# A change to a kernel

A Trainium2 kernel in Tile for eight cores. Each change is traced through the code before it is run; then its result is given, and at the end why.

## The inputs

From the reference program:

~~~python
kernel_name = 'mk_xattn_seq_d1_seqx_r4_04629a'
~~~

The reference program's inputs, by name, type and shape, before any split over the cores:

~~~text
x: bfloat16 [4, 1024, 256]
ctx_1024: bfloat16 [4, 77, 256]
L0_xattn_sa_ln_g: bfloat16 [256]
L0_xattn_sa_ln_b: bfloat16 [256]
L0_xattn_sa_in_w: bfloat16 [768, 256]
L0_xattn_sa_in_b: bfloat16 [768]
L0_xattn_sa_out_w: bfloat16 [256, 256]
L0_xattn_sa_out_b: bfloat16 [256]
L0_xattn_ca_q_ln_g: bfloat16 [256]
L0_xattn_ca_q_ln_b: bfloat16 [256]
L0_xattn_ca_kv_ln_g: bfloat16 [256]
L0_xattn_ca_kv_ln_b: bfloat16 [256]
L0_xattn_ca_in_w: bfloat16 [768, 256]
L0_xattn_ca_in_b: bfloat16 [768]
L0_xattn_ca_out_w: bfloat16 [256, 256]
L0_xattn_ca_out_b: bfloat16 [256]
L0_xattn_moe_ln_g: bfloat16 [256]
L0_xattn_moe_ln_b: bfloat16 [256]
L0_xattn_router_w: bfloat16 [8, 256]
L0_xattn_router_b: bfloat16 [8]
L0_xattn_e_fc1_w: bfloat16 [8, 1024, 256]
L0_xattn_e_fc1_b: bfloat16 [8, 1024]
L0_xattn_e_fc2_w: bfloat16 [8, 256, 1024]
L0_xattn_e_fc2_b: bfloat16 [8, 256]
~~~

## The kernel

This version passes the check below.

~~~python
import concourse.bass as bass
import concourse.tile as tile
from concourse import mybir
from concourse.masks import make_identity
BF = mybir.dt.bfloat16
F32 = mybir.dt.float32
U32 = mybir.dt.uint32
ACT = mybir.ActivationFunctionType
ALU = mybir.AluOpType
AX = mybir.AxisListType
P = 128
D = 256
S = 1024
OWN = 512
H = 16
NE = 8
FF = 1024
KC = 77
PRE = "L0_xattn_"
def input_shard_spec():
    b = ("core_a", "core_b")
    return {"x": (b, None, None), "ctx_1024": (b, None, None)}
def kernel(tc, ins, outs):
    nc = tc.nc
    w = {k[len(PRE):]: v for k, v in ins.items() if k.startswith(PRE)}
    with (
        tc.sbuf_pool(name="const", bufs=1) as cp,
        tc.sbuf_pool(name="work", bufs=2) as wp,
        tc.psum_pool(name="psum", bufs=1) as pp,
    ):
        Kernel(nc, tc, ins, w, outs[0], cp, wp, pp).run()
class SaUnit:
    def __init__(self, k, t, hq, kc):
        self.k, self.t, self.hq, self.kc = k, t, hq, kc
    def scores(self):
        k, kc = self.k, self.kc
        self.sc = k.big()
        for b in range(2):
            k.nc.tensor.matmul(self.sc[:, b, :].rearrange("p (h q) -> p h q", h=4), k.kT[:, self.hq, kc * P:(kc + 1) * P],
                               k.qM[:, self.hq, 4 * b:4 * b + 4, self.t * P:(self.t + 1) * P], start=True, stop=True)
    def exp(self):
        self.ex = self.k.wp.tile([P, 2, 512], BF, name="ex", tag="ex", bufs=4)
        self.k.nc.scalar.activation(self.ex[:], self.sc[:], ACT.Exp, scale=0.25)
    def av(self):
        k, kc, hq = self.k, self.kc, self.hq
        e = self.ex[:].rearrange("p a b -> p (a b)")
        if kc == 0:
            k.sa_acc = k.acc((P, 8, 32))
            k.nc.tensor.matmul(k.sa_acc[:].rearrange("p a b -> p (a b)"), k.zero[0:1, 0:P], k.zero[0:1, 0:256], start=True, stop=False)
        for h in range(8):
            k.nc.tensor.matmul(k.sa_acc[:, h, 0:17], e[:, h * P:(h + 1) * P], k.V[:, kc, hq * 8 + h, :], start=False, stop=kc == 7 and h == 7)
        if kc == 7:
            k.normalize(0, self.t, hq, k.sa_acc, k.a_tok)
            if hq == 1:
                k.side.append(k.chain(self.t))
class CaUnit:
    def __init__(self, k, t, hq, q2T):
        self.k, self.t, self.hq, self.q2T, self.done = k, t, hq, q2T, False
    def scores(self):
        k = self.k
        self.sc = k.big()
        f = self.sc[:].rearrange("p a b -> p (a b)")
        for h in range(8):
            k.nc.tensor.matmul(f[:KC, h * P:(h + 1) * P], k.k2M[:, self.hq, h, :], self.q2T[:, self.hq, :], start=True, stop=True)
    def exp(self):
        self.ex = self.k.wp.tile([P, 2, 512], BF, name="ex", tag="ex", bufs=4)
        self.k.nc.scalar.activation(self.ex[:KC], self.sc[:KC], ACT.Exp, scale=0.25)
    def av(self):
        k = self.k
        acc = k.misc((P, 8, 32))
        e = self.ex[:].rearrange("p a b -> p (a b)")
        for h in range(8):
            k.nc.tensor.matmul(acc[:, h, 0:17], e[:KC, h * P:(h + 1) * P], k.V2[:KC, self.hq * 8 + h, :], start=True, stop=True)
        k.normalize(1, self.t, self.hq, acc, k.a2_tok)
        self.done = True
class Kernel:
    def __init__(self, nc, tc, ins, w, out, cp, wp, pp):
        self.nc, self.tc, self.ins, self.w, self.out = nc, tc, ins, w, out
        self.cp, self.wp, self.pp = cp, wp, pp
        self.halves = pp.tile([P, 2, 256], F32, name="halves")
        self.turn = 0
    def big(self, shape=(P, 2, 512), dt=F32):
        return self.pp.tile(list(shape), dt, name="big", tag="big", bufs=3)
    def acc(self, shape=(P, 512), dt=F32):
        return self.pp.tile(list(shape), dt, name="acc", tag="acc", bufs=1)
    def misc(self, shape=(P, 256), dt=F32):
        self.turn = 1 - self.turn
        a = self.halves[:, self.turn, :]
        n = 1
        for d in shape[1:]:
            n *= d
        if dt != F32:
            a = a.bitcast(dt)
        a = a[0:shape[0], 0:n]
        if len(shape) == 3:
            a = a.rearrange("p (a b) -> p a b", a=shape[1])
        return a
    def const(self, shape, dt, name):
        return self.cp.tile(list(shape), dt, name=name)
    def run(self):
        self.load()
        E = mybir.EngineType
        with self.tc.manual_schedule(engines={E.PE, E.Activation, E.DVE, E.Pool}):
            self.start()
            self.attention()
            self.moe()
            self.gather()
    def load(self):
        nc, w = self.nc, self.w
        const = self.const
        x, ctx = self.ins["x"], self.ins["ctx_1024"]
        self.xs = const([P, 8, D], BF, "xs")
        self.vecE = const([3, D], BF, "vecE")
        self.vecL = const([7, D], BF, "vecL")
        self.wT = {nm: const([P, 2, 3 * D], BF, f"{nm}_wT") for nm in ("sa", "ca")}
        self.woT = {nm: const([P, 2, D], BF, f"{nm}_woT") for nm in ("sa", "ca")}
        self.bc = {}
        for nm in ("sa", "ca"):
            self.bc[nm, "v"] = const([P, D], BF, f"{nm}_vb")
            self.bc[nm, "o"] = const([P, D], BF, f"{nm}_ob")
        self.rb = const([P, NE], BF, "rb")
        self.rw = const([NE, D], BF, "rw")
        self.b1 = const([64, P], BF, "b1")
        self.b2 = const([NE, D], BF, "b2")
        self.cx = const([P, D], BF, "cx")
        self.w1T = const([P, NE, 2, FF], BF, "w1T")
        self.w2T = const([P, NE, 8, D], BF, "w2T")
        for i, k in enumerate(("sa_ln_g", "sa_ln_b")):
            nc.scalar.dma_start(out=self.vecE[i:i + 1, :], in_=w[k][:].unsqueeze(0))
        nc.scalar.dma_start(out=self.vecE[2:3, :], in_=w["sa_in_b"][0:256].unsqueeze(0))
        nc.scalar.preload_act_table_set("natural_log_exp_and_others")
        dma = nc.sync.dma_start
        for hf in range(2):
            dma(out=self.xs[:, hf * 4:(hf + 1) * 4, :], in_=x[0, hf * 512:(hf + 1) * 512, :].rearrange("(t p) d -> p t d", p=P))
        nc.sync.dma_start_transpose(self.wT["sa"][:], w["sa_in_w"][:, :])
        dma(out=self.bc["sa", "v"][:], in_=w["sa_in_b"][512:768].partition_broadcast(P))
        dma(out=self.cx[:KC, :], in_=ctx[0, :, :])
        for i, k in enumerate(("ca_q_ln_g", "ca_q_ln_b", "ca_kv_ln_g", "ca_kv_ln_b", "moe_ln_g", "moe_ln_b")):
            dma(out=self.vecL[i:i + 1, :], in_=w[k][:].unsqueeze(0))
        dma(out=self.vecL[6:7, :], in_=w["ca_in_b"][0:256].unsqueeze(0))
        nc.sync.dma_start_transpose(self.wT["ca"][:], w["ca_in_w"][:, :])
        dma(out=self.bc["ca", "v"][:], in_=w["ca_in_b"][512:768].partition_broadcast(P))
        dma(out=self.bc["sa", "o"][:], in_=w["sa_out_b"][:].partition_broadcast(P))
        dma(out=self.bc["ca", "o"][:], in_=w["ca_out_b"][:].partition_broadcast(P))
        nc.sync.dma_start_transpose(self.woT["sa"][:], w["sa_out_w"][:, :])
        nc.sync.dma_start_transpose(self.woT["ca"][:], w["ca_out_w"][:, :])
        dma(out=self.rb[:], in_=w["router_b"][:].partition_broadcast(P))
        dma(out=self.rw[:], in_=w["router_w"][:, :])
        dma(out=self.b1[:], in_=w["e_fc1_b"][:, :].rearrange("e (c p) -> (e c) p", p=P))
        dma(out=self.b2[:], in_=w["e_fc2_b"][:, :])
        for e in range(NE):
            nc.sync.dma_start_transpose(self.w1T[:, e], w["e_fc1_w"][e, :, :])
            nc.sync.dma_start_transpose(self.w2T[:, e], w["e_fc2_w"][e, :, :])
    def start(self):
        nc, const = self.nc, self.const
        pid = nc.partition_id()
        self.half = half = pid % 2
        self.ident = const([P, P], BF, "ident")
        make_identity(nc, self.ident[:])
        self.eps = const([P, 1], F32, "eps")
        nc.gpsimd.memset(self.eps[:], 1e-5)
        self.mask = const([P, 8], F32, "mask")
        nc.gpsimd.memset(self.mask[:], 1.0)
        nc.gpsimd.affine_select(out=self.mask[:], in_=self.mask[:], pattern=[[-16, 8]], compare_op=ALU.is_ge, fill=0.0, base=0, channel_multiplier=1)
        nc.gpsimd.affine_select(out=self.mask[:], in_=self.mask[:], pattern=[[16, 8]], compare_op=ALU.is_ge, fill=0.0, base=15, channel_multiplier=-1)
        self.V = const([P, 8, H, 17], BF, "V")
        nc.gpsimd.memset(self.V[:, :, :, 16:17], 1.0)
        self.V2 = const([P, H, 17], BF, "V2")
        nc.gpsimd.memset(self.V2[:, :, 16:17], 1.0)
        self.zero = const([P, 512], BF, "zero")
        nc.vector.memset(self.zero[:], 0.0)
        xh = const([P, 8, D], BF, "xh")
        nst = const([P, 8, 2], F32, "nst")
        mv = const([P, 8, 2], F32, "mv0")
        rs = const([P, 8], F32, "rs0")
        junk = const([P, D], F32, "junk")
        hT = self.hT = const([P, 2, S], BF, "hT")
        lnE = self.lnE = const([P, 2, 3], F32, "lnE")
        self.kT = const([P, 2, S], BF, "kT")
        self.qc = const([P, 2, OWN], BF, "qc")
        self.qM = const([P, 2, 8, OWN], BF, "qM")
        warm = self.big()
        for i in range(10):
            nc.tensor.matmul(warm[:, i % 2, :], self.zero[:, 0:P], self.zero[:], start=True, stop=True)
        def act_stats(t):
            nc.scalar.activation(junk[:], self.xs[:, t, :], ACT.Identity, scale=-1.0 / D, accum_out=nst[:, t, 0:1])
            nc.scalar.activation(junk[:], self.xs[:, t, :], ACT.Square, bias=nst[:, t, 0:1], accum_out=nst[:, t, 1:2])
        def xhat(t):
            if t < 6:
                nc.vector.tensor_scalar(xh[:, t, :], self.xs[:, t, :], mv[:, t, 0:1], rs[:, t:t + 1], ALU.subtract, ALU.mult)
            else:
                nc.vector.tensor_scalar(xh[:, t, :], self.xs[:, t, :], nst[:, t, 0:1], rs[:, t:t + 1], ALU.add, ALU.mult)
        def tr_half(hf):
            ps = self.big((P, 2, 512), BF)
            for t in range(4):
                for dc in range(2):
                    nc.tensor.transpose(ps[:, dc, t * P:(t + 1) * P], xh[:, hf * 4 + t, dc * P:(dc + 1) * P], self.ident[:])
            return ps
        def evac_half(hf, ps):
            dst = hT[:, :, hf * 512:(hf + 1) * 512]
            nc.vector.tensor_scalar(dst[:, 0], ps[:, 0, :], lnE[:, 0, 0:1], lnE[:, 0, 1:2], ALU.mult, ALU.add)
            nc.scalar.activation(dst[:, 1], ps[:, 1, :], ACT.Identity, scale=lnE[:, 1, 0:1], bias=lnE[:, 1, 1:2])
        act_stats(6)
        self.stats_many([self.xs[:, t, :] for t in range(4)], [mv[:, t, :] for t in range(4)])
        self.rstd(rs[:, 0:4], mv[:, 0:4, 1])
        act_stats(7)
        ps = self.misc((P, 2, 4), BF)
        for dc in range(2):
            nc.tensor.transpose(ps[:, dc, 0:3], self.vecE[:, dc * P:(dc + 1) * P], self.ident[:3, :3])
        self.stats_many([self.xs[:, t, :] for t in (4, 5)], [mv[:, t, :] for t in (4, 5)])
        self.rstd(rs[:, 4:6], mv[:, 4:6, 1])
        self.rstd(rs[:, 6:8], nst[:, 6:8, 1], scale=1.0 / D)
        for t in range(4):
            xhat(t)
        nc.vector.tensor_copy(lnE[:], ps[:, :, 0:3])
        p0 = tr_half(0)
        xhat(4)
        xhat(5)
        evac_half(0, p0)
        xhat(6)
        xhat(7)
        p1 = tr_half(1)
        evac_half(1, p1)
        k0 = self.k_mm(0, 0, self.big())
        self.q_proj(0, 0, 256)
        k1 = self.k_mm(0, 1, self.big())
        nc.scalar.activation(self.kT[:, 0, 0:512], k0[:, 0, :], ACT.Copy)
        self.q_mask(0, 0, 256, range(0, 6))
        for h in range(6, 8):
            nc.scalar.activation(self.qM[:, 0, h, 0:256], self.qc[:, 0, 0:256], ACT.Copy, scale=self.mask[:, h:h + 1])
        nc.vector.tensor_copy(self.kT[:, 0, 512:1024], k1[:, 0, :])
        self.xbo = const([P, 4, D], F32, "xbo")
        for t in range(4):
            nc.gpsimd.tensor_tensor(self.xbo[:, t, :], self.xs[:, bass.ds(half * 4 + t, 1), :].rearrange("p a d -> p (a d)"), self.bc["sa", "o"][:], ALU.add)
    def stats_many(self, xs, mvs):
        sts = []
        for xa in xs:
            st = self.wp.tile([P, 6], F32, name="st", tag="st", bufs=8)
            self.nc.vector.bn_stats(st[:], xa)
            sts.append(st)
        for st, mv in zip(sts, mvs):
            self.nc.vector.bn_aggr(mv, st[:])
    def stats(self, xa, mv, p=P):
        st = self.wp.tile([P, 6], F32, name="st", tag="st", bufs=8)
        self.nc.vector.bn_stats(st[:p], xa)
        self.nc.vector.bn_aggr(mv, st[:p])
    def rstd(self, r, var, scale=1.0, p=P):
        self.nc.scalar.activation(r, var, ACT.Ln, bias=self.eps[:p, 0:1], scale=scale)
        self.nc.scalar.activation(r, r, ACT.Exp, scale=-0.5)
    def k_mm(self, g, hf, ps):
        for dc in range(2):
            self.nc.tensor.matmul(ps[:, 0, :], self.wT["sa"][:, dc, D + g * P:D + (g + 1) * P], self.hT[:, dc, hf * 512:(hf + 1) * 512], start=dc == 0, stop=dc == 1)
        return ps
    def k_proj(self, g, c0):
        ps = self.misc()
        for dc in range(2):
            self.nc.tensor.matmul(ps[:], self.wT["sa"][:, dc, D + g * P:D + (g + 1) * P], self.hT[:, dc, c0:c0 + 256], start=dc == 0, stop=dc == 1)
        self.nc.vector.tensor_copy(self.kT[:, g, c0:c0 + 256], ps[:])
    def q_proj(self, g, c0, n):
        nc = self.nc
        ps = self.misc()
        for dc in range(2):
            nc.tensor.matmul(ps[:, :n], self.wT["sa"][:, dc, g * P:(g + 1) * P], self.hT[:, dc, bass.ds(self.half * OWN + c0, n)], start=dc == 0, stop=dc == 1)
        nc.vector.tensor_scalar(self.qc[:, g, c0:c0 + n], ps[:, :n], self.lnE[:, g, 2:3], None, ALU.add)
    def q_mask(self, g, c0, n, heads, eng=None):
        for h in heads:
            (eng or self.nc.vector).tensor_scalar(self.qM[:, g, h, c0:c0 + n], self.qc[:, g, c0:c0 + n], self.mask[:, h:h + 1], None, ALU.mult)
    def v_proj(self, kt):
        nc = self.nc
        ps = self.misc()
        for dc in range(2):
            nc.tensor.matmul(ps[:, :D], self.hT[:, dc, kt * P:(kt + 1) * P], self.wT["sa"][:, dc, 2 * D:3 * D], start=dc == 0, stop=dc == 1)
        nc.vector.tensor_tensor(self.V[:, kt, :, 0:16], ps[:, :D].rearrange("p (h r) -> p h r", r=16),
                                self.bc["sa", "v"][:].rearrange("p (h r) -> p h r", r=16), ALU.add)
    def background(self):
        nc, const = self.nc, self.const
        for kt in range(2, 8):
            yield lambda: self.v_proj(kt)
        for c0 in range(0, S, 256):
            yield lambda: self.k_proj(1, c0)
        yield lambda: self.q_proj(1, 0, 256)
        yield lambda: self.q_mask(1, 0, 256, range(4))
        yield lambda: self.q_mask(1, 0, 256, range(4, 8))
        for g in range(2):
            yield lambda: self.q_proj(g, 256, 256)
            yield lambda: self.q_mask(g, 256, 256, range(8), nc.gpsimd)
        self.lnL = const([P, 2, 7], F32, "lnL")
        def vecs():
            ps = self.misc((P, 2, 8), BF)
            for dc in range(2):
                nc.tensor.transpose(ps[:, dc, 0:7], self.vecL[:, dc * P:(dc + 1) * P], self.ident[:7, :7])
            nc.vector.tensor_copy(self.lnL[:], ps[:, :, 0:7])
        yield vecs
        ch = const([P, D], BF, "ch")
        cT = const([P, 2, KC], BF, "cT")
        cmv = const([P, 2], F32, "cmv")
        crs = const([P, 1], F32, "crs")
        yield lambda: self.stats(self.cx[:KC, :], cmv[:KC, :], KC)
        yield None
        yield None
        def ctx_x():
            self.rstd(crs[:KC], cmv[:KC, 1:2], p=KC)
            nc.vector.tensor_scalar(ch[:KC, :], self.cx[:KC, :], cmv[:KC, 0:1], crs[:KC, 0:1], ALU.subtract, ALU.mult)
        yield ctx_x
        def ctx_t():
            ps = self.misc((P, 2, KC + 3), BF)
            for dc in range(2):
                nc.tensor.transpose(ps[:, dc, :KC], ch[:KC, dc * P:(dc + 1) * P], self.ident[:KC, :KC])
            for dc in range(2):
                nc.vector.tensor_scalar(cT[:, dc, :], ps[:, dc, :KC], self.lnL[:, dc, 2:3], self.lnL[:, dc, 3:4], ALU.mult, ALU.add)
        yield ctx_t
        kc2 = const([P, 2, KC], BF, "kc2")
        self.k2M = const([P, 2, 8, KC], BF, "k2M")
        def ctx_k():
            ps = self.misc((P, 2, 128))
            for g in range(2):
                for dc in range(2):
                    nc.tensor.matmul(ps[:, g, :KC], self.wT["ca"][:, dc, D + g * P:D + (g + 1) * P], cT[:, dc, :], start=dc == 0, stop=dc == 1)
            nc.vector.tensor_copy(kc2[:], ps[:, :, :KC])
        yield ctx_k
        def ctx_v():
            ps = self.misc()
            for dc in range(2):
                nc.tensor.matmul(ps[:KC, :D], cT[:, dc, :], self.wT["ca"][:, dc, 2 * D:3 * D], start=dc == 0, stop=dc == 1)
            nc.vector.tensor_tensor(self.V2[:KC, :, 0:16], ps[:KC, :D].rearrange("p (h r) -> p h r", r=16),
                                    self.bc["ca", "v"][:KC, :].rearrange("p (h r) -> p h r", r=16), ALU.add)
        yield ctx_v
        def k2mask(g):
            for h in range(8):
                nc.gpsimd.tensor_scalar(self.k2M[:, g, h, :], kc2[:, g, :], self.mask[:, h:h + 1], None, ALU.mult)
        yield lambda: k2mask(0)
        yield lambda: k2mask(1)
        self.rwT = const([P, 2, NE], BF, "rwT")
        self.b1T = const([P, 64], F32, "b1T")
        def small():
            ps = self.misc((P, 128), BF)
            for dc in range(2):
                nc.tensor.transpose(ps[:, dc * NE:(dc + 1) * NE], self.rw[:, dc * P:(dc + 1) * P], self.ident[:NE, :NE])
            nc.tensor.transpose(ps[:, 64:128], self.b1[:, :], self.ident[:64, :64])
            nc.vector.tensor_copy(self.rwT[:], ps[:, 0:2 * NE].rearrange("p (c e) -> p c e", c=2))
            nc.vector.tensor_copy(self.b1T[:], ps[:, 64:128])
        yield small
        self.iota8 = const([P, NE], F32, "iota8")
        nc.gpsimd.iota(self.iota8[:], [[1, NE]], base=0, channel_multiplier=0, allow_small_or_imprecise_dtypes=True)
    def attention(self):
        nc, const = self.nc, self.const
        for nm, dt in (("x2", F32), ("x2o", F32), ("x3", F32), ("h3", BF)):
            setattr(self, nm, const([P, 4, D], dt, nm))
        self.h3T = const([P, 2, OWN], BF, "h3T")
        self.a_tok = const([P, 4, H, 16], BF, "a_tok")
        self.a2_tok = const([P, 4, H, 16], BF, "a2_tok")
        self.gate = const([P, 4, NE], F32, "gate")
        self.den = const([P, 2, 4, H], F32, "den")
        self.rcp = const([P, 2, 4, H], F32, "rcp")
        order = ((0, 0), (1, 0), (0, 1), (1, 1), (2, 0), (2, 1), (3, 0), (3, 1))
        self.stream = [SaUnit(self, t, hq, kc) for t, hq in order for kc in range(8)]
        self.stream.reverse()
        self.urgent = []
        self.side = [self.background()]
        self.fifo = []
        for i in range(3):
            self.issue()
            if i < 2:
                self.v_proj(i)
        while self.fifo or self.side:
            if self.fifo:
                u = self.fifo.pop(0)
                u.exp()
                self.issue()
                u.av()
            for g in list(self.side):
                step = next(g, self)
                if step is self:
                    self.side.remove(g)
                elif step is not None:
                    step()
            if not self.fifo:
                self.issue()
    def issue(self):
        if self.urgent:
            u = self.urgent.pop(0)
        elif self.stream:
            u = self.stream.pop()
        else:
            return
        u.scores()
        self.fifo.append(u)
    def normalize(self, which, t, hq, acc, dst):
        nc = self.nc
        den = self.den[:, which, t, hq * 8:hq * 8 + 8]
        rcp = self.rcp[:, which, t, hq * 8:hq * 8 + 8]
        nc.vector.reciprocal(rcp, acc[:, :, 16])
        nc.vector.tensor_tensor(dst[:, t, hq * 8:hq * 8 + 8, :], acc[:, :, 0:16], rcp.unsqueeze(2).broadcast_to([P, 8, 16]), ALU.mult)
        nc.vector.tensor_copy(den, acc[:, :, 16])
    def chain(self, t):
        nc, wp = self.nc, self.wp
        st = {}
        q0 = t * P
        def tr(src):
            ps = self.misc((P, 2, P), BF)
            for dc in range(2):
                nc.tensor.transpose(ps[:, dc, :], src[:, dc * P:(dc + 1) * P], self.ident[:])
            st["ps"] = ps
        def tr_a(src):
            tr(src[:, t].rearrange("p h r -> p (h r)"))
            aT = wp.tile([P, 2, P], BF, name="aT", tag="aT", bufs=2)
            nc.vector.tensor_copy(aT[:], st["ps"][:])
            st["aT"] = aT
        def outp(nm, res, dst):
            ps = self.misc((P, D))
            for dc in range(2):
                nc.tensor.matmul(ps[:], st["aT"][:, dc, :], self.woT[nm][:, dc, :], start=dc == 0, stop=dc == 1)
            nc.vector.tensor_tensor(dst[:, t, :], ps[:], res[:, t, :], ALU.add)
            mv = wp.tile([P, 2], F32, name="mv", tag="mv", bufs=2)
            self.stats(dst[:, t, :], mv[:])
            st["mv"] = mv
        def xhat(src):
            r = wp.tile([P, 1], F32, name="rstd", tag="rstd", bufs=2)
            self.rstd(r[:], st["mv"][:, 1:2])
            xh = wp.tile([P, D], BF, name="xhc", tag="xhc", bufs=2)
            nc.vector.tensor_scalar(xh[:], src[:, t, :], st["mv"][:, 0:1], r[:], ALU.subtract, ALU.mult)
            st["xh"] = xh
        def tr_h(dst, i):
            tr(st["xh"])
            for dc in range(2):
                nc.vector.tensor_scalar(dst(dc), st["ps"][:, dc, :], self.lnL[:, dc, i:i + 1], self.lnL[:, dc, i + 1:i + 2], ALU.mult, ALU.add)
        yield None
        yield lambda: tr_a(self.a_tok)
        yield lambda: outp("sa", self.xbo, self.x2)
        yield None
        yield None
        yield lambda: xhat(self.x2)
        nc.gpsimd.tensor_tensor(self.x2o[:, t, :], self.x2[:, t, :], self.bc["ca", "o"][:], ALU.add)
        h2T = wp.tile([P, 2, P], BF, name="h2T", tag="h2T", bufs=2)
        yield lambda: tr_h(lambda dc: h2T[:, dc, :], 0)
        q2T = wp.tile([P, 2, P], BF, name="q2T", tag="q2T", bufs=2)
        def q2p():
            ps = self.misc((P, 2, P))
            for g in range(2):
                for dc in range(2):
                    nc.tensor.matmul(ps[:, g, :], self.wT["ca"][:, dc, g * P:(g + 1) * P], h2T[:, dc, :], start=dc == 0, stop=dc == 1)
            for g in range(2):
                nc.vector.tensor_scalar(q2T[:, g, :], ps[:, g, :], self.lnL[:, g, 6:7], None, ALU.add)
        yield q2p
        yield None
        us = [CaUnit(self, t, hq, q2T) for hq in range(2)]
        self.urgent += us
        while not us[1].done:
            yield None
        yield None
        yield lambda: tr_a(self.a2_tok)
        yield lambda: outp("ca", self.x2o, self.x3)
        yield None
        yield None
        yield lambda: xhat(self.x3)
        yield lambda: tr_h(lambda dc: self.h3T[:, dc, q0:q0 + P], 4)
        lg = wp.tile([P, NE], F32, name="lg", tag="lg", bufs=2)
        mx = wp.tile([P, 8], F32, name="mx", tag="mx", bufs=2)
        ix = wp.tile([P, 8], U32, name="ix", tag="ix", bufs=2)
        ixf = wp.tile([P, 2], F32, name="ixf", tag="ixf", bufs=2)
        d = wp.tile([P, 4], F32, name="dd", tag="dd", bufs=2)
        g1 = wp.tile([P, NE], F32, name="g1", tag="g1", bufs=2)
        def logits():
            ps = self.misc()
            for dc in range(2):
                nc.tensor.matmul(ps[:, :NE], self.h3T[:, dc, t * P:(t + 1) * P], self.rwT[:, dc, :], start=dc == 0, stop=dc == 1)
            nc.vector.tensor_tensor(lg[:], ps[:, :NE], self.rb[:], ALU.add)
            nc.vector.max_with_indices(mx[:], ix[:], lg[:])
            nc.vector.tensor_tensor(d[:, 0:1], mx[:, 1:2], mx[:, 0:1], ALU.subtract)
            nc.vector.tensor_copy(ixf[:], ix[:, 0:2])
        yield logits
        yield None
        yield None
        def gates():
            nc.scalar.activation(d[:, 1:2], d[:, 0:1], ACT.Exp)
            nc.vector.tensor_scalar(d[:, 2:3], d[:, 1:2], 1.0, None, ALU.add)
            nc.vector.reciprocal(d[:, 2:3], d[:, 2:3])
            nc.vector.tensor_tensor(d[:, 3:4], d[:, 1:2], d[:, 2:3], ALU.mult)
            nc.vector.tensor_scalar(g1[:], self.iota8[:], ixf[:, 0:1], d[:, 2:3], ALU.is_equal, ALU.mult)
            nc.vector.tensor_scalar(self.gate[:, t, :], self.iota8[:], ixf[:, 1:2], d[:, 3:4], ALU.is_equal, ALU.mult)
            nc.vector.tensor_tensor(self.gate[:, t, :], self.gate[:, t, :], g1[:], ALU.add)
        yield gates
    def moe(self):
        nc, const, wp = self.nc, self.const, self.wp
        gT = const([NE, OWN], BF, "gT")
        gbf = const([P, 4, NE], BF, "gbf")
        nc.vector.tensor_copy(gbf[:], self.gate[:])
        ps = self.big((NE, OWN), BF)
        for t in range(4):
            nc.tensor.transpose(ps[:, t * P:(t + 1) * P], gbf[:, t, :], self.ident[:])
        nc.vector.tensor_copy(gT[:], ps[:])
        y = const([P, 4, D], F32, "y")
        for t in range(4):
            ps = self.misc()
            nc.tensor.matmul(ps[:, :D], gT[:, t * P:(t + 1) * P], self.b2[:, :], start=True, stop=True)
            nc.vector.tensor_tensor(y[:, t, :], ps[:, :D], self.x3[:, t, :], ALU.add)
        for e in range(NE):
            h1 = wp.tile([P, 8, OWN], BF, name="h1", tag="h1", bufs=2)
            for c2 in range(4):
                pb = self.big()
                for cc in range(2):
                    c = c2 * 2 + cc
                    for dc in range(2):
                        nc.tensor.matmul(pb[:, cc, :], self.w1T[:, e, dc, c * P:(c + 1) * P], self.h3T[:, dc, :], start=dc == 0, stop=dc == 1)
                    nc.scalar.activation(h1[:, c, :], pb[:, cc, :], ACT.Gelu, bias=self.b1T[:, e * 8 + c:e * 8 + c + 1])
            for t in range(4):
                ps = self.acc() if t % 2 else self.misc()
                for c in range(8):
                    nc.tensor.matmul(ps[:, :D], h1[:, c, t * P:(t + 1) * P], self.w2T[:, e, c, :], start=c == 0, stop=c == 7)
                nc.vector.scalar_tensor_tensor(y[:, t, :], ps[:, :D], self.gate[:, t, e:e + 1], y[:, t, :], ALU.mult, ALU.add)
        self.yb = const([P, 4, D], BF, "yb")
        for t in range(4):
            nc.vector.tensor_copy(self.yb[:, t, :], y[:, t, :])
    def gather(self):
        nc, tc = self.nc, self.tc
        every = self.const([P, 8, 1024], BF, "every")
        with tc.collective(replica_groups=[list(range(8))], shared_outs=[every[:]], sems=1) as cc:
            (recv,) = cc.sems
            inc = cc.remote_dma_broadcast_einops(every[:], self.yb[:].rearrange("p t d -> p (t d)"), remote_sem=recv, repeat="R p f -> S p R f")
            cc.wait_inc(recv, inc, acquire=[every[:]])
        for r in range(8):
            nc.sync.dma_start(out=self.out[r // 2, (r % 2) * 512:(r % 2 + 1) * 512, :].rearrange("(t p) d -> p t d", p=P),
                              in_=every[:, r, :].rearrange("p (t d) -> p t d", t=4))
~~~

## The check

Each version is built for the chip and then run in the instruction-level simulator with its race detector on. The run must end, and the outputs must be finite and agree with the reference within bounds. A version can fail by a data race, a semaphore race, a deadlock, NaN or inf, wrong values, a read of memory that it has not written, or a refusal by the build. The simulator fills memory that was never written with NaN and refuses most reads of bytes that still belong to an earlier tile. Tile gives a tile its slot at its first write; tiles of one tag take their slots in the order in which the code first writes them, while other ready work may be reordered; a deadlock over slots is found when the kernel is built.

## Change 1, to the kernel above

~~~diff
--- before.py
+++ after.py
@@ -5,6 +5,8 @@
 BF = mybir.dt.bfloat16
 F32 = mybir.dt.float32
 U32 = mybir.dt.uint32
+I32 = mybir.dt.int32
+F16 = mybir.dt.float16
 ACT = mybir.ActivationFunctionType
 ALU = mybir.AluOpType
 AX = mybir.AxisListType
@@ -16,6 +18,10 @@
 NE = 8
 FF = 1024
 KC = 77
+BLK = 64
+NBLK = 24
+NPAIR = NBLK // 2
+SLOTS = BLK * NBLK
 PRE = "L0_xattn_"
 def input_shard_spec():
     b = ("core_a", "core_b")
@@ -120,7 +126,7 @@
             self.bc[nm, "o"] = const([P, D], BF, f"{nm}_ob")
         self.rb = const([P, NE], BF, "rb")
         self.rw = const([NE, D], BF, "rw")
-        self.b1 = const([64, P], BF, "b1")
+        self.b1 = const([NE, FF], BF, "b1")
         self.b2 = const([NE, D], BF, "b2")
         self.cx = const([P, D], BF, "cx")
         self.w1T = const([P, NE, 2, FF], BF, "w1T")
@@ -146,7 +152,7 @@
         nc.sync.dma_start_transpose(self.woT["ca"][:], w["ca_out_w"][:, :])
         dma(out=self.rb[:], in_=w["router_b"][:].partition_broadcast(P))
         dma(out=self.rw[:], in_=w["router_w"][:, :])
-        dma(out=self.b1[:], in_=w["e_fc1_b"][:, :].rearrange("e (c p) -> (e c) p", p=P))
+        dma(out=self.b1[:], in_=w["e_fc1_b"][:, :])
         dma(out=self.b2[:], in_=w["e_fc2_b"][:, :])
         for e in range(NE):
             nc.sync.dma_start_transpose(self.w1T[:, e], w["e_fc1_w"][e, :, :])
@@ -165,6 +171,22 @@
         nc.gpsimd.affine_select(out=self.mask[:], in_=self.mask[:], pattern=[[16, 8]], compare_op=ALU.is_ge, fill=0.0, base=15, channel_multiplier=-1)
         self.V = const([P, 8, H, 17], BF, "V")
         nc.gpsimd.memset(self.V[:, :, :, 16:17], 1.0)
+        self.iota8 = const([P, NE], F32, "iota8")
+        nc.gpsimd.iota(self.iota8[:], [[1, NE]], base=0, channel_multiplier=0, allow_small_or_imprecise_dtypes=True)
+        self.iotaS = const([P, SLOTS], F16, "iotaS")
+        nc.gpsimd.iota(self.iotaS[:], [[1, SLOTS]], base=0, channel_multiplier=0, allow_small_or_imprecise_dtypes=True)
+        self.ones = const([P, P], BF, "ones")
+        nc.gpsimd.memset(self.ones[:], 1.0)
+        self.upper = const([P, P], BF, "upper")
+        nc.gpsimd.affine_select(out=self.upper[:], in_=self.ones[:], pattern=[[1, P]], compare_op=ALU.is_ge, fill=0.0, base=-1, channel_multiplier=-1)
+        self.prefix = const([NE, 2, NE], BF, "prefix")
+        nc.gpsimd.memset(self.prefix[:], float(BLK))
+        nc.gpsimd.affine_select(out=self.prefix[:, 0, :], in_=self.prefix[:, 0, :], pattern=[[1, NE]], compare_op=ALU.is_ge, fill=0.0, base=-1, channel_multiplier=-1)
+        nc.gpsimd.affine_select(out=self.prefix[:, 1, :], in_=self.prefix[:, 1, :], pattern=[[1, NE]], compare_op=ALU.is_ge, fill=0.0, base=0, channel_multiplier=-1)
+        self.iotaB = const([NE, NBLK], F32, "iotaB")
+        nc.gpsimd.iota(self.iotaB[:], [[BLK, NBLK]], base=0, channel_multiplier=0, allow_small_or_imprecise_dtypes=True)
+        self.iotaP = const([P, NPAIR], F32, "iotaP")
+        nc.gpsimd.iota(self.iotaP[:], [[P, NPAIR]], base=0, channel_multiplier=1, allow_small_or_imprecise_dtypes=True)
         self.V2 = const([P, H, 17], BF, "V2")
         nc.gpsimd.memset(self.V2[:, :, 16:17], 1.0)
         self.zero = const([P, 512], BF, "zero")
@@ -283,7 +305,8 @@
         yield lambda: self.q_mask(1, 0, 256, range(4, 8))
         for g in range(2):
             yield lambda: self.q_proj(g, 256, 256)
-            yield lambda: self.q_mask(g, 256, 256, range(8), nc.gpsimd)
+            for hh in range(4):
+                yield lambda: self.q_mask(g, 256, 256, range(2 * hh, 2 * hh + 2))
         self.lnL = const([P, 2, 7], F32, "lnL")
         def vecs():
             ps = self.misc((P, 2, 8), BF)
@@ -331,17 +354,12 @@
         yield lambda: k2mask(0)
         yield lambda: k2mask(1)
         self.rwT = const([P, 2, NE], BF, "rwT")
-        self.b1T = const([P, 64], F32, "b1T")
         def small():
             ps = self.misc((P, 128), BF)
             for dc in range(2):
                 nc.tensor.transpose(ps[:, dc * NE:(dc + 1) * NE], self.rw[:, dc * P:(dc + 1) * P], self.ident[:NE, :NE])
-            nc.tensor.transpose(ps[:, 64:128], self.b1[:, :], self.ident[:64, :64])
             nc.vector.tensor_copy(self.rwT[:], ps[:, 0:2 * NE].rearrange("p (c e) -> p c e", c=2))
-            nc.vector.tensor_copy(self.b1T[:], ps[:, 64:128])
         yield small
-        self.iota8 = const([P, NE], F32, "iota8")
-        nc.gpsimd.iota(self.iota8[:], [[1, NE]], base=0, channel_multiplier=0, allow_small_or_imprecise_dtypes=True)
     def attention(self):
         nc, const = self.nc, self.const
         for nm, dt in (("x2", F32), ("x2o", F32), ("x3", F32), ("h3", BF)):
@@ -349,7 +367,11 @@
         self.h3T = const([P, 2, OWN], BF, "h3T")
         self.a_tok = const([P, 4, H, 16], BF, "a_tok")
         self.a2_tok = const([P, 4, H, 16], BF, "a2_tok")
-        self.gate = const([P, 4, NE], F32, "gate")
+        self.gate = const([P, 4, NE], BF, "gate")
+        self.pick = const([P, 2, 4, NE], F32, "pick")
+        self.A = const([P, 4, NE], BF, "A")
+        self.rank = const([P, 4, NE], F32, "rank")
+        self.xm = const([P, 4, D], BF, "xm")
         self.den = const([P, 2, 4, H], F32, "den")
         self.rcp = const([P, 2, 4, H], F32, "rcp")
         order = ((0, 0), (1, 0), (0, 1), (1, 1), (2, 0), (2, 1), (3, 0), (3, 1))
@@ -417,8 +439,8 @@
         def xhat(src):
             r = wp.tile([P, 1], F32, name="rstd", tag="rstd", bufs=2)
             self.rstd(r[:], st["mv"][:, 1:2])
-            xh = wp.tile([P, D], BF, name="xhc", tag="xhc", bufs=2)
-            nc.vector.tensor_scalar(xh[:], src[:, t, :], st["mv"][:, 0:1], r[:], ALU.subtract, ALU.mult)
+            xh = self.xm[:, t, :]
+            nc.vector.tensor_scalar(xh, src[:, t, :], st["mv"][:, 0:1], r[:], ALU.subtract, ALU.mult)
             st["xh"] = xh
         def tr_h(dst, i):
             tr(st["xh"])
@@ -466,58 +488,165 @@
                 nc.tensor.matmul(ps[:, :NE], self.h3T[:, dc, t * P:(t + 1) * P], self.rwT[:, dc, :], start=dc == 0, stop=dc == 1)
             nc.vector.tensor_tensor(lg[:], ps[:, :NE], self.rb[:], ALU.add)
             nc.vector.max_with_indices(mx[:], ix[:], lg[:])
+            nc.vector.tensor_copy(ixf[:], ix[:, 0:2])
             nc.vector.tensor_tensor(d[:, 0:1], mx[:, 1:2], mx[:, 0:1], ALU.subtract)
-            nc.vector.tensor_copy(ixf[:], ix[:, 0:2])
+            for k in range(2):
+                nc.vector.tensor_scalar(self.pick[:, k, t, :], self.iota8[:], ixf[:, k:k + 1], None, ALU.is_equal)
+            nc.vector.tensor_tensor(self.A[:, t, :], self.pick[:, 0, t, :], self.pick[:, 1, t, :], ALU.add)
         yield logits
         yield None
         yield None
         def gates():
             nc.scalar.activation(d[:, 1:2], d[:, 0:1], ACT.Exp)
+            ps = self.misc((P, NE))
+            nc.tensor.matmul(ps[:], self.upper[:], self.A[:, t, :], start=True, stop=t == 0)
+            for k in range(t):
+                nc.tensor.matmul(ps[:], self.ones[:], self.A[:, k, :], start=False, stop=k == t - 1)
+            nc.vector.tensor_copy(self.rank[:, t, :], ps[:])
             nc.vector.tensor_scalar(d[:, 2:3], d[:, 1:2], 1.0, None, ALU.add)
             nc.vector.reciprocal(d[:, 2:3], d[:, 2:3])
             nc.vector.tensor_tensor(d[:, 3:4], d[:, 1:2], d[:, 2:3], ALU.mult)
-            nc.vector.tensor_scalar(g1[:], self.iota8[:], ixf[:, 0:1], d[:, 2:3], ALU.is_equal, ALU.mult)
-            nc.vector.tensor_scalar(self.gate[:, t, :], self.iota8[:], ixf[:, 1:2], d[:, 3:4], ALU.is_equal, ALU.mult)
-            nc.vector.tensor_tensor(self.gate[:, t, :], self.gate[:, t, :], g1[:], ALU.add)
+            nc.vector.tensor_scalar(g1[:], self.pick[:, 0, t, :], d[:, 2:3], None, ALU.mult)
+            nc.vector.scalar_tensor_tensor(self.gate[:, t, :], self.pick[:, 1, t, :], d[:, 3:4], g1[:], ALU.mult, ALU.add)
         yield gates
     def moe(self):
         nc, const, wp = self.nc, self.const, self.wp
+        nc.scalar.preload_act_table_set("gelu_and_others")
+        cnt = self.misc((NE, 1))
+        for t in range(4):
+            nc.tensor.matmul(cnt, self.A[:, t, :], self.ones[:, 0:1], start=t == 0, stop=t == 3)
+        cn = const([NE, 1], F32, "cn")
+        nc.vector.tensor_copy(cn[:], cnt)
+        more = const([NE, NBLK], F32, "more")
+        nc.vector.tensor_scalar(more[:], self.iotaB[:], cn[:], None, ALU.is_lt)
+        nb = const([NE, 1], F32, "nb")
+        nc.vector.tensor_reduce(nb[:], more[:], axis=AX.X, op=ALU.add)
+        nbb = const([NE, 1], BF, "nbb")
+        nc.vector.tensor_copy(nbb[:], nb[:])
+        pre = const([NE, 2, NE], BF, "pre")
+        nc.vector.tensor_scalar(pre[:], self.prefix[:], nb[:], None, ALU.mult)
+        ps = self.misc((P, 2, NE))
+        nc.tensor.matmul(ps.rearrange("p a b -> p (a b)"), self.ones[0:NE, :], pre[:].rearrange("p a b -> p (a b)"), start=True, stop=True)
+        ps2 = self.misc((NE, 2))
+        for i in range(2):
+            nc.tensor.matmul(ps2[:, i:i + 1], self.prefix[:, i, :], nbb[:], start=True, stop=True)
+        lim = const([P, 2, NE], F32, "lim")
+        nc.vector.tensor_copy(lim[:], ps)
+        nc.vector.tensor_tensor(self.rank[:], self.rank[:], lim[:, 0:1, :].broadcast_to([P, 4, NE]), ALU.add)
+        sel = const([P, 2, 4, NE], F32, "sel")
+        nc.vector.tensor_tensor(sel[:], self.pick[:], self.rank[:].unsqueeze(1).broadcast_to([P, 2, 4, NE]), ALU.mult)
+        slot = const([P, 2, 4], F32, "slot")
+        nc.vector.tensor_reduce(slot[:], sel[:], axis=AX.X, op=ALU.add)
+        disp = self.qM[:].rearrange("p a b c -> p (a b c)")[:, 0:4 * SLOTS].rearrange("p (t s) -> p t s", t=4)
+        self.ev = const([P, NPAIR, 4, P], BF, "comb")
+        comb = self.ev
+        xd = [const([P, 2, 512], BF, f"xd{g}") for g in range(3)]
+        hot = const([NE, SLOTS], BF, "hot")
+        tmp = const([NE, 512], BF, "hottmp")
+        own = const([NE, 2], F32, "own")
+        def dispatch(g):
+            cs = slice(g * 512, (g + 1) * 512)
+            for t in range(4):
+                nc.vector.tensor_scalar(disp[:, t, cs], self.iotaS[:, cs], slot[:, 0, t:t + 1], None, ALU.is_equal)
+                nc.vector.scalar_tensor_tensor(disp[:, t, cs], self.iotaS[:, cs], slot[:, 1, t:t + 1], disp[:, t, cs], ALU.is_equal, ALU.add)
+                nc.sync.dma_start_transpose(comb[:, 4 * g:4 * g + 4, t, :], disp[:, t, cs])
+            ps = self.big()
+            for t in range(4):
+                for dc in range(2):
+                    nc.tensor.matmul(ps[:, dc, :], self.xm[:, t, dc * P:(dc + 1) * P], disp[:, t, cs], start=t == 0, stop=t == 3)
+            nc.vector.tensor_scalar(xd[g][:, 0, :], ps[:, 0, :], self.lnL[:, 0, 4:5], self.lnL[:, 0, 5:6], ALU.mult, ALU.add)
+            nc.scalar.activation(xd[g][:, 1, :], ps[:, 1, :], ACT.Identity, scale=self.lnL[:, 1, 4:5], bias=self.lnL[:, 1, 5:6])
+        dispatch(0)
+        nc.vector.tensor_copy(own[:], ps2)
+        for g in range(3):
+            cs = slice(g * 512, (g + 1) * 512)
+            nc.vector.tensor_scalar(tmp[:], self.iotaS[0:NE, cs], own[:, 1:2], None, ALU.is_lt)
+            nc.vector.scalar_tensor_tensor(hot[:, cs], self.iotaS[0:NE, cs], own[:, 0:1], tmp[:], ALU.is_ge, ALU.mult)
+        past = const([1, NBLK, NE], F32, "past")
+        nc.vector.tensor_tensor(past[:], self.iotaB[0:1, :].unsqueeze(2).broadcast_to([1, NBLK, NE]), lim[0:1, 1:2, :].broadcast_to([1, NBLK, NE]), ALU.is_ge)
+        be = const([1, NBLK], F32, "be")
+        nc.vector.tensor_reduce(be[:], past[:], axis=AX.X, op=ALU.add)
+        bei = const([1, NBLK], I32, "bei")
+        nc.vector.tensor_scalar(bei[:], be[:], float(NE - 1), None, ALU.min)
+        _, ex = nc.values_load_multi_w_load_instructions(bei[0:1, :], engines=(mybir.EngineType.PE,), min_val=0, max_val=NE - 1)
+        gps = self.misc((P, NPAIR, NE))
+        mine = const([P, NPAIR, NE], F32, "mine")
+        under = const([P, NPAIR, NE], F32, "under")
+        ip = self.iotaP[:].unsqueeze(2).broadcast_to([P, NPAIR, NE])
+        nc.vector.tensor_tensor(mine[:], ip, lim[:, 0:1, :].broadcast_to([P, NPAIR, NE]), ALU.is_ge)
+        nc.vector.tensor_tensor(under[:], ip, lim[:, 1:2, :].broadcast_to([P, NPAIR, NE]), ALU.is_lt)
+        nc.vector.tensor_tensor(mine[:], mine[:], under[:], ALU.mult)
+        gsl = const([P, NPAIR], F32, "gsl")
+        y = self.big((P, 2, 2, 256))
         gT = const([NE, OWN], BF, "gT")
-        gbf = const([P, 4, NE], BF, "gbf")
-        nc.vector.tensor_copy(gbf[:], self.gate[:])
-        ps = self.big((NE, OWN), BF)
-        for t in range(4):
-            nc.tensor.transpose(ps[:, t * P:(t + 1) * P], gbf[:, t, :], self.ident[:])
-        nc.vector.tensor_copy(gT[:], ps[:])
-        y = const([P, 4, D], F32, "y")
-        for t in range(4):
-            ps = self.misc()
-            nc.tensor.matmul(ps[:, :D], gT[:, t * P:(t + 1) * P], self.b2[:, :], start=True, stop=True)
-            nc.vector.tensor_tensor(y[:, t, :], ps[:, :D], self.x3[:, t, :], ALU.add)
-        for e in range(NE):
-            h1 = wp.tile([P, 8, OWN], BF, name="h1", tag="h1", bufs=2)
+        h1 = [const([P, 8, 512], BF, f"h1{g}") for g in range(2)]
+        def fc1(g):
             for c2 in range(4):
                 pb = self.big()
                 for cc in range(2):
                     c = c2 * 2 + cc
+                    nc.tensor.matmul(pb[:, cc, :], self.b1[:, c * P:(c + 1) * P], hot[:, g * 512:(g + 1) * 512], start=True, stop=False)
+                    for b in range(8):
+                        for dc in range(2):
+                            nc.tensor.matmul(pb[:, cc, b * BLK:(b + 1) * BLK],
+                                             self.w1T[:, bass.ds(ex[g * 8 + b], 1), dc, c * P:(c + 1) * P].rearrange("p a f -> p (a f)"),
+                                             xd[g][:, dc, b * BLK:(b + 1) * BLK], start=False, stop=b == 7 and dc == 1)
+                nc.scalar.activation(h1[g % 2][:, 2 * c2:2 * c2 + 2, :], pb[:], ACT.Gelu)
+        def gates(g):
+            for b in range(4 * g, 4 * g + 4):
+                for t in range(4):
+                    nc.tensor.matmul(gps[:, b, :], disp[:, t, b * P:(b + 1) * P], self.gate[:, t, :], start=t == 0, stop=t == 3)
+            cs = slice(4 * g, 4 * g + 4)
+            nc.vector.tensor_tensor(under[:, cs, :], gps[:, cs, :], mine[:, cs, :], ALU.mult)
+            nc.vector.tensor_reduce(gsl[:, cs], under[:, cs, :], axis=AX.X, op=ALU.add)
+        def fc2(g):
+            for b in range(4):
+                pair = g * 4 + b
+                ps = self.acc((P, 2, P))
+                for k in range(2):
                     for dc in range(2):
-                        nc.tensor.matmul(pb[:, cc, :], self.w1T[:, e, dc, c * P:(c + 1) * P], self.h3T[:, dc, :], start=dc == 0, stop=dc == 1)
-                    nc.scalar.activation(h1[:, c, :], pb[:, cc, :], ACT.Gelu, bias=self.b1T[:, e * 8 + c:e * 8 + c + 1])
-            for t in range(4):
-                ps = self.acc() if t % 2 else self.misc()
-                for c in range(8):
-                    nc.tensor.matmul(ps[:, :D], h1[:, c, t * P:(t + 1) * P], self.w2T[:, e, c, :], start=c == 0, stop=c == 7)
-                nc.vector.scalar_tensor_tensor(y[:, t, :], ps[:, :D], self.gate[:, t, e:e + 1], y[:, t, :], ALU.mult, ALU.add)
+                        for c in range(8):
+                            nc.tensor.matmul(ps[:, dc, k * BLK:(k + 1) * BLK],
+                                             self.w2T[:, bass.ds(ex[2 * pair + k], 1), c, dc * P:(dc + 1) * P].rearrange("p a f -> p (a f)"),
+                                             h1[g % 2][:, c, b * P + k * BLK:b * P + (k + 1) * BLK], start=c == 0, stop=c == 7)
+                eT = wp.tile([P, 2, P], BF, name="eT", tag="eT", bufs=2)
+                nc.scalar.activation(eT[:], ps[:], ACT.Copy)
+                ps = self.misc((P, D), BF)
+                for dc in range(2):
+                    nc.tensor.transpose(ps[:, dc * P:(dc + 1) * P], eT[:, dc, :], self.ident[:])
+                eo = wp.tile([P, D], BF, name="eo", tag="eo", bufs=4)
+                nc.vector.tensor_scalar(eo[:], ps, gsl[:, pair:pair + 1], None, ALU.mult)
+                for t in range(4):
+                    nc.tensor.matmul(y[:, t // 2, t % 2, :], comb[:, pair, t, :], eo[:], start=False, stop=pair == NPAIR - 1 and t % 2 == 1)
+        for k in range(2):
+            nc.tensor.matmul(y[:, k].rearrange("p a b -> p (a b)"), self.zero[0:1, 0:P], self.zero[0:1, :], start=True, stop=False)
+        gates(0)
+        fc1(0)
+        dispatch(1)
+        gates(1)
+        ps3 = self.misc((NE, OWN), BF)
+        for t in range(4):
+            nc.tensor.transpose(ps3[:, t * P:(t + 1) * P], self.gate[:, t, :], self.ident[:])
+        nc.vector.tensor_copy(gT[:], ps3)
+        for t in range(4):
+            nc.tensor.matmul(y[:, t // 2, t % 2, :], gT[:, t * P:(t + 1) * P], self.b2[:], start=False, stop=False)
+        fc1(1)
+        fc2(0)
+        dispatch(2)
+        gates(2)
+        fc1(2)
+        fc2(1)
+        fc2(2)
         self.yb = const([P, 4, D], BF, "yb")
         for t in range(4):
-            nc.vector.tensor_copy(self.yb[:, t, :], y[:, t, :])
+            nc.vector.tensor_tensor(self.yb[:, t, :], y[:, t // 2, t % 2, :], self.x3[:, t, :], ALU.add)
     def gather(self):
         nc, tc = self.nc, self.tc
-        every = self.const([P, 8, 1024], BF, "every")
-        with tc.collective(replica_groups=[list(range(8))], shared_outs=[every[:]], sems=1) as cc:
+        every = self.w1T[:].rearrange("p e c f -> p e (c f)")[:, :, 0:1024]
+        with tc.collective(replica_groups=[list(range(8))], shared_outs=[every], sems=1) as cc:
             (recv,) = cc.sems
-            inc = cc.remote_dma_broadcast_einops(every[:], self.yb[:].rearrange("p t d -> p (t d)"), remote_sem=recv, repeat="R p f -> S p R f")
-            cc.wait_inc(recv, inc, acquire=[every[:]])
+            inc = cc.remote_dma_broadcast_einops(every, self.yb[:].rearrange("p t d -> p (t d)"), remote_sem=recv, repeat="R p f -> S p R f")
+            cc.wait_inc(recv, inc, acquire=[every])
         for r in range(8):
             nc.sync.dma_start(out=self.out[r // 2, (r % 2) * 512:(r % 2 + 1) * 512, :].rearrange("(t p) d -> p t d", p=P),
                               in_=every[:, r, :].rearrange("p (t d) -> p t d", t=4))
~~~

### Trace

1. The hunks, in order.
- Constants: `I32`, `F16`, `BLK=64`, `NBLK=24`, `NPAIR=12`, `SLOTS=1536`.
- `b1` becomes `[8, 1024]` bf16, loaded without the rearrange.
- `start`: new Pool-written tiles `iota8`, `iotaS` (fp16, 1536 columns), `ones`, `upper`, `prefix`, `iotaB`, `iotaP`.
- `background`: the second `q_mask` moves to DVE in 8 steps; `b1T` and the late `iota8` go.
- `attention`: `gate` becomes bf16; `pick`, `A`, `rank`, `xm` are new.
- `xhat` writes `xm[:, t]`; tag `xhc` goes.
- `logits`/`gates`: `pick`, `A`, and `rank` through a `misc` half.
- `moe`: sorted dispatch. `disp` aliases `qM`; new `comb`, `xd`, `hot`, `h1`; `gps`, `ps2`, `ps3` in `halves`; `y` in tag `big`; `fc2` in tag `acc`; register-indexed `w1T`/`w2T`.
- `gather`: `every` aliases `w1T`.

2. SBUF, bytes per partition, since growth is large.
- Load: `w1T` 32768, `w2T` 32768, `xs` 4096, `wT` 6144, `woT` 2048, `bc` 2048, `b1` 2048, five 512-byte tiles 2560: about 84.5 KB.
- Start: `iotaS` 3072, `V` 4352, `xh` 4096, `hT` 4096, `kT` 4096, `qc` 2048, `qM` 16384, `xbo` 4096, `zero` 1024, `junk` 1024, small tiles about 2000: about 46.3 KB.
- Background: `k2M` 2464 and small tiles, about 3.7 KB.
- Attention: 12288 + 2048×5 + small, about 24 KB.
- Moe: `comb` 12288, `xd` 6144, `hot` 3072, `tmp` 1024, `h1` 16384, `gT` 1024, `yb` 2048, small about 2500: about 44.5 KB.
- Work: `ex` 8192, `aT`/`h2T`/`q2T`/`eT` 4096, `eo` 2048: about 14.7 KB.
The sum is near 218 KB if `w1T` is 32768. That figure needs a check: 8×2×1024×2 = 32768, and `w2T` 8×8×256×2 = 32768, so the load line is 32768×2 + 18944 = 84480. Recounting the total: 84.5+46.3+3.7+24+44.5+14.7 = 217.7 thousand bytes, about 212.6 KiB.

3. Does that disagree with the passing code? There the moe part held `gT` 1024, `y` 4096, `yb` 2048, `every` 16384, `h1` 2×8192: about 40 KB, with `b1` 256, no `iotaS`, no `xm`. That total is about 84.5−1.8 + 46.3−3.8 + 3.9 + 21.8 + 40 + (8192+3072+1024+400 = 12.7) = 203.6 thousand, 198.8 KiB, inside the roughly 208 KiB (212,992 bytes) the Trainium skill, "SBUF — State Buffer", calls usable on trn2. The new total needs a byte count.

4. Byte count after the change.
- Load: 4096+512+512+6144+2048+2048+16+512+2048+512+512+65536 = 84496.
- Start: ident 256, eps 4, mask 32, V 4352, iota8 32, iotaS 3072, ones 256, upper 256, prefix 32, iotaB 96, iotaP 48, V2 544, zero 1024, xh 4096, nst 64, mv 64, rs 32, junk 1024, hT 4096, lnE 24, kT 4096, qc 2048, qM 16384, xbo 4096 = 46028.
- Background: 56+512+308+8+4+308+2464+32 = 3692.
- Attention: 12288 + h3 2048 + h3T 2048 + 2048 + 2048 + xm 2048 + 64+256+64+128+512+512 = 24064. `h3` is never written; if it takes no slot, 22016.
- Moe: comb 12288, xd 6144, hot 3072, tmp 1024, h1 16384, gT 1024, yb 2048, past 768, mine 384, under 384, sel 256, more 96, be 96, bei 96, lim 64, gsl 48, others about 82 = 44258.
- Work: 8192+4096+2048+192+about 330 = 14858.
Total 217,396 (215,348 without `h3`), above 212,992 and below 229,376 (224 KiB). That holds only if all tiles are live together. Tile releases a tile after its last access; whether a single-slot tag's bytes are reused by another tag is not printed, and the exact limit of the pool is not printed either. Space is a live risk, not a proven one.

5. Tag `big`, 3 slots of 2 banks; with `acc` and `halves` that is 8 banks, unchanged. First writes in code order: `dispatch(0)` ps, then `y` by the zero matmuls, then `fc1(0)` pb×4, `dispatch(1)`, and so on. `y` holds one slot until `yb`; the others turn over two slots, each freed by an ACT or DVE read traced right after its writes. With free-pool allocation no cycle forms.

6. `misc` turns in `moe`. Call the half of `cnt` A. Then `ps` B, `ps2` A, `gps` B, `ps3` A. `cn` is copied before `ps2` is written, `lim` before `gps`, and `own` is copied before `ps3`. `fc2(0)` calls `misc((P, D), BF)` four times: B, A, B, A. The bf16 view covers bytes 0–511 of the half; `gps` is 96 fp32, bytes 0–383 of B. `gates(0)` and `gates(1)` have already reduced into `gsl[:, 0:8]`. `gates(2)` then writes `gps[:, 8:12]` with `start=t == 0` and reads it at once, after the pair-2 `eo` read. Nothing live is lost. The `start=True` per block clears bits only between finished groups.

7. `fc2` groups: (k, dc) run one after another in one bank with `start=c == 0`; each finishes before the next clears bits, and the data stays. In `fc1` the bias matmul writes the whole bank with `start=True`; block matmuls add on top. In `dispatch`, `dc` 0 and 1 sit in separate banks. `y` is zeroed per bank, then only accumulated.

8. Slot arithmetic. `upper[p, j]` is 1 for j−p−1 ≥ 0, so `rank` counts earlier tokens; `lim[0]` = 64×(blocks of earlier experts). 1024 picks need at most 16+7 = 23 blocks, under 24. `iotaS` up to 1535 is exact in fp16; `pre` = 64×nb with nb ≤ 8 is exact in bf16. `be` counts experts whose end ≤ block start, capped at 7 in `bei`. `xm[:, t]` ends holding the hat of `x3`, and the second write follows `tr_h(…, 0)`'s read. Empty slots get `gsl` 0 and zero `comb` rows.

9. The register operand in `fc1`: `self.w1T[:, bass.ds(ex[g * 8 + b], 1), dc, …]` is the second argument, `lhsT`, the stationary operand that LDWEIGHTS loads. The passing code's only register slice on PE, `self.hT[:, dc, bass.ds(self.half * OWN + c0, n)]`, is the moving operand. Whether a weights load may take a register offset, the Trainium skill does not say. `fc2` does the same with `w2T`. 24 PE registers are also held at once.

10. DMA transpose from `disp` in SBUF to `comb[:, 4g:4g+4, t, :]`: 2-byte dtype, SBUF destination, 128 partitions, offsets multiples of 256 bytes, all on SP as one stream. These meet the constraints in the Trainium skill, "DMA: Bandwidth & Descriptors".

11. `gather`. Each core's broadcast writes `yb` into every peer's `w1T[:, R, 0, :]`. A peer still in `fc1(2)` reads those bytes. `shared_outs=[every]` names the region, and a ready signal before peers write would close this; how the collective works inside is not printed. The region is a sliced view with stride 2048 elements, and a cross-core race is possible.

12. Weighing. The values, PSUM groups and `big` slots trace clean. Two build-time risks come before any run: an SBUF total of 215,348–217,396 bytes against about 212,992 usable, and register-indexed stationary operands in `fc1` and `fc2`. The reuse of `qM` and `w1T` recovers 28 KB, yet the count stays over the usable figure. The `w1T` race ranks below, being met only at run time. The forecast is a refusal by the build.

Verdict before the run: the build refuses it (chance of passing: 22 in 100).

### Result

The version was refused by the build.

~~~text
ValueError: Not enough space for pool "work" with 14.75 kb per partition, max_allocated=0 in MemoryType.SB. There was 9.78125 kb per partition left
Pool allocated at kernel.py:40
~~~

## Trying a fix

The message gives this: pool "work" needs 14.75 kb and 9.78125 kb are left, 4.96875 kb (5088 bytes) short. A repair must free that much. The three `xd` tiles cost 6144 bytes, while `hT` and `kT`, already shaped for them, are dead in `moe`.

~~~diff
--- before.py
+++ after.py
@@ -541,5 +541,5 @@
         self.ev = const([P, NPAIR, 4, P], BF, "comb")
         comb = self.ev
-        xd = [const([P, 2, 512], BF, f"xd{g}") for g in range(3)]
+        xd = [self.hT[:, :, 0:512], self.hT[:, :, 512:1024], self.kT[:, :, 0:512]]
         hot = const([NE, SLOTS], BF, "hot")
         tmp = const([NE, 512], BF, "hottmp")
~~~

Three tiles of 2048 bytes go, so 6144 bytes return against 5088 missing, and 1056 stay free. The views keep shape and dtype. `hT` is last read by the projections and `kT` by the self-attention scores, all traced before `dispatch`, and Tile orders the new writes after them. The risks left are what the space refusal hid: the register-indexed weights, 24 PE registers, and the gather into `w1T`. Chance of passing: 77 in 100.

The patched version passed the check.

The run confirms that 6144 bytes suffice and that nothing in the patched version fails the check; the patched version was not run on a chip. The patch cures the space fault and gives up no part of the change. The views do tie the `xd` writes to the last reads of `hT` and `kT`. The never-written `h3` may be another place to trim, if it takes a slot, but its 2048 bytes alone would not reach 5088.

## Why change 1 failed

Every tag of a `bufs=1` pool keeps its own slot, and `const` is placed before `work`. That rule is inferred from the message and a recount with slots rounded up to 32 bytes: `const` 202,816 plus `work` 15,104 gives 217,920. The limit then comes to 212,832, close to the roughly 208 KiB of step 3. The passing kernel fitted, at 203,744 by the same count.

On a chip. The build refuses this version, so no program exists and nothing reaches a chip.

The trace in hindsight. Step 4's byte count decided it. Its 14,858 for `work` and 217,396 in all leave out slot rounding.

Step 4 left open the pool limit and whether tags share bytes. The recount reaches about 208 KiB only if `const` tags share none. By that inference step 4's sentence that the total holds only if all tiles are live together is false: `xh` is last read in `start`, long before `comb` is written, and both count. With `h3` counted the limit is 212,832, which is 160 below 208 KiB; without it the limit would be 210,784. That `h3` takes its 2,048 is inferred from the closer fit. The shortfall is the same either way.

Step 9 (register offset on the stationary operand) and step 11 (`every` over `w1T`, resting on the unprinted inside of the collective) concern lines that the patched version keeps. Neither stops the build or the simulator there; on hardware neither has been run.

To carry over. When a change adds large tiles to an SBUF pool, add up every tag of every SBUF pool open at the same time, each times its `bufs`, unwritten tiles included and slots rounded up, and compare the sum with about 208 KiB per partition. A tile that is no longer used gave nothing back here until a later buffer was written as a view of it.
